# A change to a kernel

A Trainium2 kernel in Tile for eight cores. Each change is traced through the code before it is run; then its result is given, and at the end why.

## The inputs

From the reference program:

~~~python
kernel_name = 'mk_adj_resnorm_d1_adj_r2_68ea5c'
_drawn_inputs = setup_float32
def setup_float32(seed: int=0):
    np.random.seed(seed)
    _w = jnp.asarray
    def _rec_inputs():
        import jax
        import jax.numpy as jnp
        _gk = jax.random.key(0)
        x = -0.0005207 + 1.001 * jax.random.normal(jax.random.fold_in(_gk, 1), (4096, 128), jnp.float32)
        _a = jax.random.bernoulli(jax.random.fold_in(_gk, 2), 0.000976562, (4096, 4096))
        _a = jnp.logical_or(_a, jnp.eye(4096, dtype=bool))
        _af = _a.astype(jnp.float32)
        adj = _af
        return (x, adj)
    x, adj = _rec_inputs()
    def _L0_gnn_setup():
        import jax, jax.numpy as jnp
        import numpy as np
        N = 4096
        D_IN = 128
        D_OUT = 128
        key = jax.random.key(0)
        k_x, k_a, k_w, k_bias = jax.random.split(key, 4)
        x = jax.random.normal(k_x, (N, D_IN), dtype=jnp.float32)
        A_shape = jax.random.randint(k_a, (N, N), 0, 2).astype(jnp.float32)
        A_shape = A_shape.at[jnp.arange(N), jnp.arange(N)].set(1.0)
        lim = 1.0 / np.sqrt(D_IN)
        W = jax.random.uniform(k_w, (D_OUT, D_IN), jnp.float32, -lim, lim)
        bias = jax.random.uniform(k_bias, (D_OUT,), jnp.float32, -lim, lim)
        b = jnp.ones((1,), dtype=jnp.float32)
        return {'x': x, 'A_shape': A_shape, 'W': W, 'bias': bias, 'b': b}
    _L0_gnn_all = _L0_gnn_setup()
    _L0_gnn_in = {k: v for k, v in _L0_gnn_all.items() if k in ('W', 'bias', 'b')}
    del _L0_gnn_all
    return {'x': x, 'adj': adj, 'L0_gnn_W': _L0_gnn_in['W'], 'L0_gnn_bias': _L0_gnn_in['bias'], 'L0_gnn_b': _L0_gnn_in['b']}
def setup_float32(seed=0):
    import zlib
    import numpy as np
    out = dict(_drawn_inputs(seed))
    spreads = {}
    factors = {}
    for name, (base, spread) in spreads.items():
        noise = np.random.default_rng([zlib.crc32(name.encode()), seed]).standard_normal(out[name].shape)
        drawn = base * np.exp(spread * noise) if base else spread * noise
        out[name] = jnp.asarray(drawn.astype(out[name].dtype))
    for name, factor in factors.items():
        out[name] = (out[name] * factor).astype(out[name].dtype)
    return out
def setup_inputs():
    return {k: jnp.asarray(v).astype(jnp.bfloat16) for k, v in setup_float32(0).items()}
~~~

## The kernel

This version passes the check below.

~~~python
from contextlib import ExitStack
from concourse import bass, mybir
import concourse.masks as masks
from concourse.libnrt import PhysicalAddress, get_dma_mask_from_physical, logical_to_physical_core_id
F32 = mybir.dt.float32
BF = mybir.dt.bfloat16
ACT = mybir.ActivationFunctionType
ALU = mybir.AluOpType
N, D, P, B = 4096, 128, 128, 512
DW = D + 2
RAW = (1,)
POOL, SP = mybir.EngineType.Pool, mybir.EngineType.SP
def input_shard_spec():
    return {}
def _route(arm, rank):
    base = arm.logical - arm.logical % 8
    pa = PhysicalAddress.from_phys(logical_to_physical_core_id(base + rank, arm.node_id_4), node_id=arm.node_id_4)
    return pa
def _mask(src, dst):
    return get_dma_mask_from_physical(src.phys, dst.phys)
ORDER = """
S0 xc1 V0 R3 at4 xt3 xe3 R2 ta0 R4 tb0 S4 th4 ea0 xt2 va0 fa0 ex4 ha0 xe2 xt4 fb0 hb0 S1 eb0 th1 xe4 es0 e2_4 xc0
vb0 xc2 at5 e1_4 ex1 at1 e2_1 S2 et4 av4 th2 oj0 ex2 es4 oc0 X0 S5 et1 th5 oj4 e1_1 av1 es1 oc4 S3 ex5 at3 e2_2 xc3
th3 W0 oj1 et2 e2_5 S6 e1_5 ex3 X4 th6 at2 av5 ex6 oc1 es2 e2_3 oj2 e1_3 et3 oc2 es3 e2_6 S8 at6 xc4 th8 X2 oj3 et5
X1 oc3 av3 ok3 S7 es5 et6 od3 oj5 e1_2 W4 at7 es6 xb0 aw3 oc5 oj6 av2 X3 W1 e1_6 th7 ps0 W2 ex7 oc6 pq0 X5 av6 at8
e1_7 W3 ra1 ra0 av7 X6 wq0 aw2 aw6 ex8 aw4 e1_8 W5 ya0 pa0 ld0 ps1 we0 W6 pb0 aw1 aw5 pc0 pq1 rb1 pd0 aw8 rb0 pe0
yb0 pa1 pb1 pf0 rc0 pc1 pd1 qa0 qb0 pe1 mb1 pf1 rc1 qb1 sh0 qa1 sh1
""".split()
STEPS = [(1, 0), (2, 0), (3, 0), (4, 0), (1, 1), (2, 1), (3, 1), (0, 0), (0, 1)]
SENT = (1, 2, 3, 4)
EARLY = 1
def kernel(tc, ins, outs):
    nc = tc.nc
    x, adj, W, bias, b = ins["x"], ins["adj"], ins["L0_gnn_W"], ins["L0_gnn_bias"], ins["L0_gnn_b"]
    out = outs[0]
    pid = nc.sync.partition_id()
    off = [nc.sync.snap(((pid + k) % 8) * B) for k in range(5)]
    with (
        tc.sbuf_pool(name="const", bufs=1) as cp,
        tc.sbuf_pool(name="work", bufs=8) as wp,
        tc.psum_pool(name="ps_s", bufs=1) as ps_s,
        tc.psum_pool(name="ps_a", bufs=2) as ps_a,
        tc.psum_pool(name="ps_e", bufs=1) as ps_e,
        tc.psum_pool(name="ps_o", bufs=1) as ps_o,
        tc.manual_schedule(engines={mybir.EngineType.PE, mybir.EngineType.Activation, mybir.EngineType.DVE,
                                    mybir.EngineType.Pool, mybir.EngineType.SP}),
        ExitStack() as stack,
    ):
        bb = cp.tile([P, 1], BF, name="bb")
        wt = cp.tile([P, D], BF, name="wt")
        bias_b = cp.tile([P, D], BF, name="bias_b")
        xN = cp.tile([P, 4, DW], BF, name="xN")
        xq = {k: cp.tile([P, 4, D], BF, name=f"xq{k}") for k in range(5)}
        x1 = {k: cp.tile([P, 4, DW], BF, name=f"x1_{k}") for k in range(5)}
        xI = xq[0]
        xb = cp.tile([P, 4, D], BF, name="xb")
        aIJ = {k: cp.tile([P, 4, 256 if k == 4 else B], BF, name=f"aij{k}") for k in range(5)}
        aJI = {k: cp.tile([P, 4, 256 if k == 4 else B], BF, name=f"aji{k}") for k in (1, 2, 3, 4)}
        eps = cp.tile([P, 1], F32, name="eps")
        warm = cp.tile([P, B], BF, name="warm")
        idf = cp.tile([P, P], F32, name="idf")
        idb = cp.tile([P, P], BF, name="idb")
        bs = cp.tile([P, 1], F32, name="bs")
        rb = {k: cp.tile([P, 4 if k else 6], F32, name=f"rb{k}") for k in range(5)}
        def load_x(k):
            nc.sync.dma_start(out=xq[k][:].rearrange("p (a t) d -> p a (t d)", t=2),
                              in_=x[bass.ds(off[k], B), :].rearrange("(a p t) d -> p a (t d)", a=2, t=2))
        def load_ij(k):
            nc.sync.dma_start(
                out=aIJ[k][:],
                in_=adj[bass.ds(off[0], B), bass.ds(off[k], B)].rearrange("(t p) j -> p t j", p=P))
        def load_ij0(a):
            nc.sync.dma_start(
                out=aIJ[0][:, 2 * a:2 * a + 2],
                in_=adj[bass.ds(off[0] + 256 * a, 256), bass.ds(off[0], B)].rearrange("(t p) j -> p t j", p=P))
        def load_ji(k):
            for a in range(2):
                yield nc.sync.dma_start(
                    out=aJI[k][:, 2 * a:2 * a + 2],
                    in_=adj[bass.ds(off[k] + 256 * a, 256), bass.ds(off[0], B)].rearrange("(p t) j -> p t j", t=2))
        def load_x4():
            side = pid // 4
            off4.append(nc.sync.snap(off[4] + side * 256))
            off4.append(nc.sync.snap(off[4] + (1 - side) * 256))
            for a in range(2):
                nc.sync.dma_start(out=xq[4][:, 2 * a:2 * a + 2],
                                  in_=x[bass.ds(off4[a], 256), :].rearrange("(p t) d -> p t d", t=2))
        def load_ij4():
            for a in range(2):
                nc.sync.dma_start(
                    out=aIJ[4][:, 2 * a:2 * a + 2],
                    in_=adj[bass.ds(off[0] + 256 * a, 256), bass.ds(off4[a], 256)].rearrange("(t p) j -> p t j", p=P))
        def load_ji4():
            for a in range(2):
                nc.sync.dma_start(
                    out=aJI[4][:, 2 * a:2 * a + 2],
                    in_=adj[bass.ds(off4[a], 256), bass.ds(off[0] + 256 * a, 256)].rearrange("(p t) j -> p t j", t=2))
        off4 = []
        nc.scalar.preload_act_table(ACT.Sqrt)
        nc.scalar.dma_start(out=bb[:], in_=b[:].partition_broadcast(P))
        nc.gpsimd.memset(warm[:], 0.0)
        nc.gpsimd.memset(xN[:, :, D:DW], 1.0)
        for k in range(5):
            nc.gpsimd.memset(x1[k][:, :, D:DW], 1.0)
        nc.gpsimd.memset(eps[:], 1e-5)
        load_x(0)
        load_x(1)
        load_ij(1)
        load_x(2)
        load_x(3)
        load_x4()
        masks.make_identity(nc, idf[:])
        def warm_up(n):
            wps = ps_e.tile([P, B], F32, name="oj")
            for _ in range(n):
                nc.tensor.matmul(out=wps[:], lhsT=warm[:, 0:P], rhs=warm[:], start=True, stop=True)
        parts = [(k, a) for k in (1, 2, 3) for a in range(2)] + [(4, 0)]
        send = {p: cp.tile([P, 4 if p[0] == 4 else 2, DW], BF, name=f"send{p[0]}{p[1]}") for p in parts}
        recv = {p: cp.tile([P, 4 if p[0] == 4 else 2, DW], BF, name=f"recv{p[0]}{p[1]}") for p in parts}
        got = [cp.tile([P, 2, DW], BF, name=f"got{a}") for a in range(2)]
        def received(k, a):
            return recv[4, 0][:, 2 * a:2 * a + 2] if k == 4 else recv[k, a][:]
        every = cp.tile([P, 2, 8, 2 * D], BF, name="every")
        mine = cp.tile([P, 2, 2 * D], BF, name="mine")
        outv = out.rearrange("(r a p t) d -> p a r (t d)", r=8, a=2, t=2)
        cc = stack.enter_context(tc.collective(
            replica_groups=[list(range(8))],
            shared_outs=[rb[k][:] for k in (1, 2, 3, 4)] + [recv[p][:] for p in parts]
            + [every[:, 0], every[:, 1]], sems=13))
        warm_up(8)
        nc.vector.tensor_copy(out=idb[:], in_=idf[:])
        nc.vector.tensor_scalar(out=bs[:], in0=bb[:], scalar1=0.125, scalar2=None, op0=ALU.mult)
        ss = cp.tile([P, 4], F32, name="ss")
        nrm = cp.tile([P, 4], F32, name="nrm")
        rn = cp.tile([P, 4], F32, name="rn")
        junk = cp.tile([P, D], BF, name="junk")
        junk2 = cp.tile([P, 2, D], BF, name="junk2")
        xnI = cp.tile([P, 4, D], BF, name="xnI")
        xnq = {k: cp.tile([P, 4, D], BF, name=f"xnq{k}") for k in (1, 2, 3, 4) if k not in RAW}
        xnT = {k: cp.tile([P, 4, P], BF, name=f"xnT{k}") for k in range(1, 5)}
        ownT = cp.tile([P, B], BF, name="ownT")
        xnT[0] = ownT[:].rearrange("d (t q) -> d t q", q=P)
        wT = cp.tile([P, D], BF, name="wT")
        for t in (0, 1):
            nc.scalar.activation(out=junk[:], in_=xI[:, t], func=ACT.Square, accum_out=ss[:, t:t + 1])
            nc.vector.scalar_tensor_tensor(out=junk2[:, t], in0=xI[:, 2 + t], scalar=1.0, in1=xI[:, 2 + t],
                                           op0=ALU.mult, op1=ALU.mult, accum_out=ss[:, 2 + t:3 + t])
        nc.scalar.activation(out=nrm[:], in_=ss[:], func=ACT.Sqrt)
        nc.scalar.preload_act_table_set("exp_and_others")
        def raw_t(k, pool, tag):
            pt = pool.tile([P, 4, P], BF, name=tag)
            for t in range(4):
                nc.tensor.transpose(out=pt[:, t], in_=xq[k][:, t], identity=idb[:])
            return pt
        pt = {1: raw_t(1, ps_e, "oj")}
        T = {}
        def transposed_adj(n):
            k, half = STEPS[n]
            early = EARLY and STEPS[n] == (1, 1)
            T["at", n] = at = (ps_e if early else ps_a).tile([P, 8, P], BF, name="oj" if early else "at")
            for c in range(8):
                jt, it = (2 * half + c // 4, c % 4) if 1 <= k <= 3 else (c // 2, 2 * half + c % 2)
                if k == 4:
                    it = 2 * (c // 4) + c % 2
                col = 0 if k == 4 else 256 * (jt // 2)
                src = aIJ[k][:, it, col:col + 256].rearrange("p (q t) -> p t q", t=2)[:, jt % 2]
                nc.tensor.transpose(out=at[:, c], in_=src, identity=idb[:])
        nc.vector.reciprocal(out=rn[:], in_=nrm[:])
        pt0 = ps_a.tile([P, 4, P], BF, name="at")
        for t in range(4):
            nc.vector.tensor_scalar(out=xnI[:, t], in0=xI[:, t], scalar1=rn[:, t:t + 1], scalar2=None, op0=ALU.mult)
            nc.tensor.transpose(out=pt0[:, t], in_=xnI[:, t], identity=idb[:])
        nc.vector.tensor_copy(out=xnT[1][:], in_=pt[1][:])
        transposed_adj(0)
        nc.vector.tensor_copy(out=ownT[:].rearrange("d (t q) -> d t q", q=P), in_=pt0[:])
        nc.gpsimd.tensor_scalar(out=rb[0][:, 4:6], in0=rn[:, 0:2], scalar1=bs[:, 0:1], scalar2=None, op0=ALU.mult)
        ready = nc.gpsimd.tensor_scalar(out=rb[0][:, 0:4], in0=rn[:], scalar1=bs[:, 0:1], scalar2=None, op0=ALU.mult)
        for arm in tc.SwitchCoreId([POOL], n=128):
            for k in (1, 2, 3, 4):
                dst = _route(arm, (arm.logical - k) % 8)
                lo = 2 * (((arm.logical - k) % 8) // 4) if k == 4 else 0
                cc.remote_dma(rb[k][:], rb[0][:, lo:lo + 4], remote_sem=cc.sems[8 + k], pid=dst.pnc,
                              routing_id=dst.rid, dma_engine_mask=_mask(arm.pa, dst))
        for d in load_ji(1):
            tc.add_manual_dep(d.ins, ready.ins.name,
                              mybir.DependencyInfo(mybir.DependencyClass.Sync, mybir.DependencyReason.DATA),
                              reason="the sends go ahead of these loads")
        load_ij(2)
        nc.sync.dma_start(out=xN[:, :, 0:D], in_=x[bass.ds(off[0], B), :].rearrange("(t p) d -> p t d", p=P))
        list(load_ji(2))
        load_ij(3)
        list(load_ji(3))
        load_ij4()
        load_ji4()
        load_ij0(0)
        load_ij0(1)
        nc.sync.dma_start(out=wt[:], in_=W[:, :])
        nc.sync.dma_start(out=bias_b[:], in_=bias[:].partition_broadcast(P))
        def op_V(_):
            for arm in tc.SwitchCoreId([POOL], n=128):
                for k in (1, 2, 3, 4):
                    src = _route(arm, (arm.logical + k) % 8)
                    cc.wait_inc(cc.sems[8 + k], _mask(src, arm.pa).bit_count(), acquire=[rb[k][:]])
        def op_R(k):
            nc.gpsimd.tensor_tensor(out=xnq[k][:], in0=xq[k][:],
                                    in1=rb[k][:].unsqueeze(2).to_broadcast([P, 4, D]), op=ALU.mult)
        def op_xc(k):
            nc.gpsimd.tensor_copy(out=x1[k][:, :, 0:D], in_=xq[k][:])
        def op_xb(_):
            nc.gpsimd.tensor_tensor(out=xb[:], in0=xI[:], in1=bias_b[:].unsqueeze(1).to_broadcast([P, 4, D]),
                                    op=ALU.add)
        acc = [ps_o.tile([P, 2, DW], F32, name=f"acc{a}") for a in range(2)]
        first = [True, True]
        def accumulate(a, t, lhsT, rhs):
            nc.tensor.matmul(out=acc[a][:, t], lhsT=lhsT, rhs=rhs, start=first[a], stop=True, skip_group_check=True)
            first[a] = False
        def sym(k):
            return 1 <= k <= 3
        own_nat = ownT[:].rearrange("d (a t q) -> d a q t", a=2, t=2)
        def op_S(n):
            k, half = STEPS[n]
            s = ps_s.tile([P, 2, B], F32, name="s")
            T["s", n] = [s[:, 0], ps_e.tile([P, B], F32, name="et")[:]] if n == 0 else s
            for h in range(2):
                bank = T["s", n][h] if n == 0 else s[:, h]
                if sym(k):
                    nc.tensor.matmul(out=bank, lhsT=xnT[k][:, 2 * half + h], rhs=own_nat, start=True, stop=True)
                    continue
                for j in range(2):
                    nc.tensor.matmul(out=bank[:, j * 256:j * 256 + 256], lhsT=xnT[k][:, 2 * h + j],
                                     rhs=own_nat[:, h if k == 4 else half], start=(j == 0), stop=True,
                                     skip_group_check=True)
        def half_step(h):
            k, half = STEPS[0]
            tt = wp.tile([P, B], F32, name="tth")
            c = 2 * half + h
            nc.scalar.activation(out=tt[:], in_=T["s", 0][h], func=ACT.Tanh, scale=rb[k][:, c:c + 1])
            if h == 0:
                T["g", 0] = wp.tile([P, 2, B], BF, name="g")
            nc.scalar.activation(out=T["g", 0][:, h], in_=tt[:], func=ACT.Exp, scale=8.0)
        def half_e1(h):
            if h == 0:
                T["e1", 0] = wp.tile([P, 2 * B], BF, name="e1")
            nc.vector.tensor_tensor(out=T["e1", 0][:, h * B:(h + 1) * B], in0=T["g", 0][:, h],
                                    in1=T["at", 0][:, 4 * h:4 * h + 4].rearrange("p c q -> p (c q)"), op=ALU.mult)
        def half_av(h):
            k, half = STEPS[0]
            e1 = T["e1", 0][:].rearrange("p (c q t) -> p c t q", q=P, t=2)
            for a in range(2):
                for t in range(2):
                    accumulate(a, t, e1[:, 2 * h + a, t], x1[k][:, 2 * half + h])
        def half_e2(h):
            k, half = STEPS[0]
            if h == 0:
                T["e2", 0] = wp.tile([P, 2, B], BF, name="e2")
            nc.vector.tensor_tensor(out=T["e2", 0][:, h], in0=T["g", 0][:, h], in1=aJI[k][:, 2 * half + h],
                                    op=ALU.mult)
        def half_et(h):
            if h == 0:
                T["et", 0] = ps_e.tile([P, 2, 4, P], BF, name="et")
            for it in range(4):
                nc.tensor.transpose(out=T["et", 0][:, h, it], in_=T["e2", 0][:, h, it * P:(it + 1) * P],
                                    identity=idb[:])
        def op_th(n):
            k, half = STEPS[n]
            s = T.pop(("s", n))
            T["tt", n] = tt = wp.tile([P, 2, B], F32, name="tt")
            if k in RAW:
                for h in range(2):
                    c = 2 * half + h
                    nc.scalar.activation(out=tt[:, h], in_=s[:, h], func=ACT.Tanh, scale=rb[k][:, c:c + 1])
            else:
                nc.scalar.activation(out=tt[:], in_=s[:], func=ACT.Tanh, scale=1.0 if k else bs[:, 0:1])
        def op_ex(n):
            tt = T.pop(("tt", n))
            T["g", n] = g = wp.tile([P, 2, B], BF, name="g")
            nc.scalar.activation(out=g[:], in_=tt[:], func=ACT.Exp, scale=8.0)
        def op_e1_(n):
            at = T.pop(("at", n))
            T["e1", n] = e1 = wp.tile([P, 2 * B], BF, name="e1")
            nc.vector.tensor_tensor(out=e1[:], in0=T["g", n][:].rearrange("p h q -> p (h q)"),
                                    in1=at[:].rearrange("p c q -> p (c q)"), op=ALU.mult)
        def first_use(n, a):
            k, half = STEPS[n]
            e1 = T["e1", n][:].rearrange("p (c q t) -> p c t q", q=P, t=2)
            for c in range(4 if k == 0 else 2):
                jt, col = (2 * half + c, 2 * c + a) if sym(k) else (c, c)
                if k == 4:
                    jt = col = 2 * a + c
                for t in range(2):
                    accumulate(a, t, e1[:, col, t], x1[k][:, jt])
        def op_av(n):
            first_use(n, 0)
        def op_aw(n):
            first_use(n, 1)
        def op_e2_(n):
            k, half = STEPS[n]
            T["e2", n] = e2 = wp.tile([P, 2, B], BF, name="e2")
            adj_ji = aJI[k][:].rearrange("p (a t) i -> p a (t i)", a=2) if k == 4 else aJI[k][:, 2 * half:2 * half + 2]
            nc.vector.tensor_tensor(out=e2[:], in0=T["g", n][:], in1=adj_ji, op=ALU.mult)
        def op_et(n):
            e2 = T.pop(("e2", n))
            T["et", n] = et = ps_e.tile([P, 2, 4, P], BF, name="et")
            for h in range(2):
                for it in range(4):
                    nc.tensor.transpose(out=et[:, h, it], in_=e2[:, h, it * P:(it + 1) * P], identity=idb[:])
        def op_es(n):
            et = T.pop(("et", n))
            T["ets", n] = ets = wp.tile([P, 2, 4, P], BF, name="ets")
            nc.vector.tensor_copy(out=ets[:].rearrange("p h t q -> p (h t q)").bitcast(F32),
                                  in_=et[:].rearrange("p h t q -> p (h t q)").bitcast(F32))
        def op_oj(n):
            if STEPS[n][0] == 4:
                return quadrant_oj(n, 0)
            ets = T.pop(("ets", n))
            T["oj", n] = oj = ps_e.tile([P, 2, DW], F32, name="oj")
            for h in range(2):
                for it in range(4):
                    nc.tensor.matmul(out=oj[:, h], lhsT=ets[:, h, it], rhs=xN[:, it],
                                     start=(h == 0 and it == 0), stop=True, skip_group_check=True)
        def quadrant_oj(n, a):
            T["oj", n] = oj = ps_e.tile([P, 2, DW], F32, name="oj")
            for h in range(2):
                for it in range(2):
                    nc.tensor.matmul(out=oj[:, h], lhsT=T["ets", n][:, a, 2 * h + it], rhs=xN[:, 2 * a + it],
                                     start=(h == 0 and it == 0), stop=True, skip_group_check=True)
        def op_oc(n, h=0):
            nc.vector.tensor_copy(out=send[STEPS[n]][:, 2 * h:2 * h + 2], in_=T.pop(("oj", n))[:])
        def op_xt(k):
            T["xt", k] = pt = ps_a.tile([P, 4, P], BF, name="at")
            for q in range(4):
                nc.tensor.transpose(out=pt[:, q], in_=(xq if k in RAW else xnq)[k][:, q], identity=idb[:])
        def op_xe(k):
            nc.vector.tensor_copy(out=xnT[k][:, 0:4], in_=T.pop(("xt", k))[:])
        def op_wq(_):
            T["wq"] = pt = ps_a.tile([P, P], BF, name="at")
            nc.tensor.transpose(out=pt[:], in_=wt[:], identity=idb[:])
        def op_we(_):
            nc.vector.tensor_copy(out=wT[:], in_=T.pop("wq")[:])
        y = []
        def prefill(a):
            if a == 0:
                t = ps_e.tile([P, 2, D], F32, name="et")
                y.append([t[:, 0], t[:, 1]])
                nc.tensor.matmul(out=t[:].rearrange("p q d -> p (q d)"), lhsT=idb[:],
                                 rhs=xb[:, 0:2].rearrange("p q d -> p (q d)"), start=True, stop=True,
                                 skip_group_check=True)
                return
            y.append([ps_e.tile([P, D], F32, name="oj")[:], ps_s.tile([P, D], F32, name="s")[:]])
            for q in range(2):
                nc.tensor.matmul(out=y[1][q], lhsT=idb[:], rhs=xb[:, 2 + q], start=True, stop=True,
                                 skip_group_check=True)
        rs = cp.tile([P, 2, 2], F32, name="rs")
        st = cp.tile([P, 4, 6], F32, name="st")
        mv = cp.tile([P, 4, 2], F32, name="mv")
        ve = cp.tile([P, 2, 2], F32, name="ve")
        rstd = cp.tile([P, 2, 2], F32, name="rstd")
        nb = cp.tile([P, 2, 2], F32, name="nb")
        def op_pa(a):
            nc.vector.reciprocal(out=rs[:, a], in_=acc[a][:, :, D])
            T["u", a] = u = wp.tile([P, 2, D], BF, name="u")
            nc.vector.tensor_tensor(out=u[:], in0=acc[a][:, :, 0:D],
                                    in1=rs[:, a].unsqueeze(2).to_broadcast([P, 2, D]), op=ALU.mult)
        def op_pb(a):
            T["up", a] = up = ps_a.tile([P, 2, P], BF, name="at")
            for q in range(2):
                nc.tensor.transpose(out=up[:, q], in_=T["u", a][:, q], identity=idb[:])
        def op_pc(a):
            T["uT", a] = uT = wp.tile([P, 2, P], BF, name="uT")
            nc.vector.tensor_copy(out=uT[:], in_=T["up", a][:])
        def op_pd(a):
            for q in range(2):
                nc.tensor.matmul(out=y[a][q], lhsT=T["uT", a][:, q], rhs=wT[:], start=False,
                                 stop=True, skip_group_check=True)
        def op_pe(a):
            for q in range(2):
                nc.vector.bn_stats(out=st[:, 2 * a + q], in_=y[a][q])
            for q in range(2):
                nc.vector.bn_aggr(out=mv[:, 2 * a + q], in_=st[:, 2 * a + q])
        def op_ld(_):
            nc.scalar.preload_act_table(ACT.Sqrt)
        def op_pf(a):
            nc.scalar.activation(out=ve[:, a], in_=mv[:, 2 * a:2 * a + 2, 1], func=ACT.Sqrt, bias=eps[:])
        def recip_std(a):
            nc.vector.reciprocal(out=rstd[:, a], in_=ve[:, a])
            if a == 0:
                nc.vector.scalar_tensor_tensor(out=nb[:, a], in0=mv[:, 2 * a:2 * a + 2, 0], scalar=-1.0,
                                               in1=rstd[:, a], op0=ALU.mult, op1=ALU.mult)
        yc = cp.tile([P, D], F32, name="yc")
        def centre():
            nc.vector.tensor_scalar(out=yc[:], in0=y[1][1], scalar1=mv[:, 3, 0:1], scalar2=None, op0=ALU.subtract)
        def norm(a, q):
            to = mine[:, a, q * D:(q + 1) * D]
            if a == 1 and q == 0:
                nc.vector.tensor_scalar(out=to, in0=y[a][q], scalar1=mv[:, 2 * a + q, 0:1],
                                        scalar2=rstd[:, a, q:q + 1], op0=ALU.subtract, op1=ALU.mult)
            elif a == 1:
                nc.scalar.activation(out=to, in_=yc[:], func=ACT.Copy, scale=rstd[:, a, q:q + 1])
            else:
                nc.scalar.activation(out=to, in_=y[a][q], func=ACT.Identity, scale=rstd[:, a, q:q + 1],
                                     bias=nb[:, a, q:q + 1])
        def op_X(n):
            p = STEPS[n]
            sem = cc.sems[parts.index(p)]
            for arm in tc.SwitchCoreId([POOL], n=128):
                rk = arm.logical % 8
                dst = _route(arm, (rk + p[0]) % 8)
                pieces = [(recv[p][:], send[p][:])]
                if p[0] == 4:
                    g = rk // 4
                    pieces = [(recv[p][:, 2 * (h ^ g):2 * (h ^ g) + 2], send[p][:, 2 * h:2 * h + 2]) for h in range(2)]
                for to, src in pieces:
                    cc.remote_dma(to, src, remote_sem=sem, pid=dst.pnc, routing_id=dst.rid,
                                  dma_engine_mask=_mask(arm.pa, dst))
        def op_W(n):
            p = STEPS[n]
            for arm in tc.SwitchCoreId([POOL], n=128):
                src = _route(arm, (arm.logical - p[0]) % 8)
                cc.wait_inc(cc.sems[parts.index(p)], _mask(src, arm.pa).bit_count() * (2 if p[0] == 4 else 1),
                            acquire=[recv[p][:]])
        def add_on_pool(a, i):
            nc.gpsimd.tensor_tensor(out=got[a][:], in0=received(SENT[0], a) if i == 1 else got[a][:],
                                    in1=received(SENT[i], a), op=ALU.add)
        def add_recv(i, a):
            src = received(SENT[3], a) if i else got[a][:]
            for t in range(2):
                accumulate(a, t, idb[:], src[:, t])
        def ship(a):
            for arm in tc.SwitchCoreId([POOL, SP], n=128):
                rk = arm.logical % 8
                if rk:
                    dst = _route(arm, 0)
                    cc.remote_dma(every[:, a, rk], mine[:, a], remote_sem=cc.sems[7 + a],
                                  pid=dst.pnc, routing_id=dst.rid, dma_engine_mask=_mask(arm.pa, dst))
                else:
                    tot = sum(_mask(_route(arm, s), arm.pa).bit_count() for s in range(1, 8))
                    cc.wait_inc(cc.sems[7 + a], tot, acquire=[every[:, a]])
                    nc.sync.dma_start(out=outv[:, a, 0], in_=mine[:, a])
                    nc.sync.dma_start(out=outv[:, a, 1:8], in_=every[:, a, 1:8])
        fns = dict(va=lambda _: half_av(0), vb=lambda _: half_av(1), ta=lambda _: half_step(0), tb=lambda _: half_step(1), ea=lambda _: half_e1(0),
                   eb=lambda _: half_e1(1), fa=lambda _: half_e2(0), fb=lambda _: half_e2(1),
                   ha=lambda _: half_et(0), hb=lambda _: half_et(1), mb=lambda _: centre(),
                   S=op_S, rc=recip_std, qa=lambda a: norm(a, 0), qb=lambda a: norm(a, 1), sh=ship, th=op_th, ex=op_ex, at=transposed_adj, e1_=op_e1_, av=op_av, aw=op_aw, e2_=op_e2_, et=op_et,
                   es=op_es, oj=op_oj, oc=op_oc, xt=op_xt, xe=op_xe, X=op_X, W=op_W, ps=lambda a: add_on_pool(a, 1), pq=lambda a: add_on_pool(a, 2), pr=lambda a: add_on_pool(a, 3), xb=op_xb,
                   ok=lambda n: quadrant_oj(n, 1), od=lambda n: op_oc(n, 1),
                   ra=lambda k: add_recv(k, 0), rb=lambda k: add_recv(k, 1), ya=prefill,
                   yb=lambda _: prefill(1), pa=op_pa, pb=op_pb, pc=op_pc, pd=op_pd, pe=op_pe, pf=op_pf,
                   ld=op_ld, xc=op_xc, R=op_R, V=op_V, wq=op_wq, we=op_we)
        for tok in ORDER:
            cut = -1
            fns[tok[:cut]](int(tok[cut:]))
~~~

## The check

Each version is built for the chip and then run in the instruction-level simulator with its race detector on. The run must end, and the outputs must be finite and agree with the reference within bounds. A version can fail by a data race, a semaphore race, a deadlock, NaN or inf, wrong values, a read of memory that it has not written, or a refusal by the build. The simulator fills memory that was never written with NaN and refuses most reads of bytes that still belong to an earlier tile. Tile gives a tile its slot at its first write; tiles of one tag take their slots in the order in which the code first writes them, while other ready work may be reordered; a deadlock over slots is found when the kernel is built.

## Change 1, to the kernel above

~~~diff
--- before.py
+++ after.py
@@ -19,12 +19,12 @@
 def _mask(src, dst):
     return get_dma_mask_from_physical(src.phys, dst.phys)
 ORDER = """
-S0 xc1 V0 R3 at4 xt3 xe3 R2 ta0 R4 tb0 S4 th4 ea0 xt2 va0 fa0 ex4 ha0 xe2 xt4 fb0 hb0 S1 eb0 th1 xe4 es0 e2_4 xc0
-vb0 xc2 at5 e1_4 ex1 at1 e2_1 S2 et4 av4 th2 oj0 ex2 es4 oc0 X0 S5 et1 th5 oj4 e1_1 av1 es1 oc4 S3 ex5 at3 e2_2 xc3
-th3 W0 oj1 et2 e2_5 S6 e1_5 ex3 X4 th6 at2 av5 ex6 oc1 es2 e2_3 oj2 e1_3 et3 oc2 es3 e2_6 S8 at6 xc4 th8 X2 oj3 et5
-X1 oc3 av3 ok3 S7 es5 et6 od3 oj5 e1_2 W4 at7 es6 xb0 aw3 oc5 oj6 av2 X3 W1 e1_6 th7 ps0 W2 ex7 oc6 pq0 X5 av6 at8
-e1_7 W3 ra1 ra0 av7 X6 wq0 aw2 aw6 ex8 aw4 e1_8 W5 ya0 pa0 ld0 ps1 we0 W6 pb0 aw1 aw5 pc0 pq1 rb1 pd0 aw8 rb0 pe0
-yb0 pa1 pb1 pf0 rc0 pc1 pd1 qa0 qb0 pe1 mb1 pf1 rc1 qb1 sh0 qa1 sh1
+S0 ta0 at4 tb0 xc1 S4 V0 R2 R3 xt2 R4 ea0 fa0 xe2 va0 fb0 ha0 th4 eb0 xt3 hb0 xe3 xt4 S1 xc4 ex4 xc2 es0 xe4 at1 at5
+e1_4 vb0 th1 e2_4 ex1 av4 S2 et4 th2 e2_1 es4 oj0 oc0 aw4 S3 e1_1 et1 oj4 X0 xb0 ex2 e2_2 es1 th3 at2 S5 ex3 oc4
+e1_2 xc3 et2 es2 W0 oj1 th5 oc1 at3 ex5 S6 e2_3 e1_5 oj2 et3 th6 oc2 es3 e2_5 ex6 at6 S7 oj3 X1 aw2 X4 et5 av5 oc3
+xc0 th7 e2_6 es5 ok3 X2 S8 W1 od3 ex7 th8 et6 X3 oj5 ps0 e1_3 es6 av2 at7 W2 oc5 pq0 ya0 e1_7 oj6 X5 av3 av1 wq0 av7
+oc6 ra0 W3 e1_6 ra1 av6 we0 at8 pa0 X6 aw6 ex8 aw3 pb0 rb1 aw1 e1_8 ld0 aw5 W5 pc0 W4 pd0 aw8 ps1 pe0 W6 pq1 rb0 pa1
+pf0 yb0 pb1 rc0 pc1 qa0 pd1 pe1 qb0 mb1 pf1 sh0 rc1 qb1 qa1 sh1
 """.split()
 STEPS = [(1, 0), (2, 0), (3, 0), (4, 0), (1, 1), (2, 1), (3, 1), (0, 0), (0, 1)]
 SENT = (1, 2, 3, 4)
~~~

### Trace

1. The diff has one hunk: it permutes `ORDER`. No function, shape or operand changes. Moves that touch shared state:
 - `ta0`, `tb0` (ScalarE, reading `s`, `et` and `rb[1]`) now precede `V0` (the Pool wait on sems 9 to 12).
 - `at`, `xt`, `wq`, `pb` on PSUM tag "at" (two slots).
 - `oj`/`ok`, `et` and `S` on the one-slot tags.
 - `av`/`aw` on `acc`; `X`/`W` on sems 0 to 6; `ps`/`pq`/`ra`/`rb` on `got` and `recv`.

2. One-slot tag "s": S0, S4, S1, S2, S3, S5, S6, S7, S8, yb. The readers in between are ta0, th4, th1, th2, th3, th5, th6, th7, th8. Each stands before the next writer. Closed.

3. Tag "oj": at4 (early) is read by `e1_4` before oj0; then oc0, oc4, oc1, oc2, oc3, od3, oc5, oc6 each stand before the next `oj`, `ok3` or `yb0`. Tag "et": after S0's second bank, `tb0` precedes `ha0`; then es0, es4, es1, es2, es3, es5, es6 precede et4, et1, et2, et3, et5, et6, ya0. Both close.

4. Tag "at", two slots: pt0, at0, xt2, xt3, xt4, at1, at5, at2, at3, at6, at7, wq, at8, pb0, pb1. at3 is written while at5 still lives, since `e1_5` comes later. Can that block? at2 was released by `e1_2`, ahead of at3. Even if rotation gave at3 the slot of at5, `e1_5` needs S5, th5, ex5, oc1 and e2_3, none of which depends on at3. At at7, `e1_3` has passed; at wq, `e1_7`; at at8, `e1_6` and `we0`; at pb1, `pc0`. No cycle.

5. Are all sums in before the epilogue? For `acc[0]`: va0, vb0, av4, av5, av2, av3, av1, av7, ra0, ra1, av6, then `pa0`. For `acc[1]`: aw4, aw2, aw6, aw3, rb1, aw1, aw5, aw8, rb0, then `pa1`, with the two half steps filling both. Each use follows its `e1` and its `xc`: xc4 before av3, xc3 before av2, xc0 before av7. Complete.

6. Exchange: X0 follows oc0, X3 follows od3, and W0 to W6 each follow their own X. `ps0` follows W0 and W1, `pq0` follows W2, `ra1` follows W3, `ps1` follows W4 and W5, `pq1` follows W6. These waits still guard their reads.

7. Now the scalars. `half_step` runs `nc.scalar.activation(out=tt[:], in_=T["s", 0][h], func=ACT.Tanh, scale=rb[k][:, c:c + 1])` with `k, half = STEPS[0]`, so k=1: h=0 reads `rb[1][:, 0:1]` and h=1 reads `rb[1][:, 1:2]`. Who writes those bytes? No local compute does; only `rb[0]` is written locally. Each core's `cc.remote_dma(rb[k][:], rb[0][:, lo:lo + 4], remote_sem=cc.sems[8 + k], ...)` fills the peer's `rb[k]`. Arrival is known only through `cc.wait_inc(cc.sems[8 + k], ..., acquire=[rb[k][:]])` in `op_V`.

8. Does anything else order `ta0` behind that arrival? The new order is `S0 ta0 at4 tb0 xc1 S4 V0`. `ta0` depends on S0, whose operands are `xnT[1]` and `ownT`; k=1 is raw, made from local `xq[1]`. at0 and the loads are local too. The core's own sends go to other cores and say nothing of what the peer sent. The Trainium skill's DMA page makes the full completion count the evidence that data has landed. No such wait stands before the two Tanh reads.

9. Could Tile draw the edge from `V0` back to `ta0`? Dependencies come from access history in code order, and the acquire comes afterwards. At most it makes `V0` wait for the earlier reads, which leaves the peer's write free to land before, during or after them. `th4`, `th1` and the `R` operations: `th4` reads `rb[1]` but stands after `V0`, as do R2, R3 and R4. Only ta0 and tb0 are exposed.

10. Tail: `ld0` follows ex8, `pf0` precedes `rc0`, `rc0` precedes `qa0`, `mb1`, `pf1` and `rc1` precede `qb1`, and `sh0` follows qa0 and qb0. Nothing is wrong there.

11. Forecast: the fault is the pair of ScalarE reads of `rb[1]` unordered with the peer's remote write. The missing order holds on every schedule, so a data race is expected first. If the read runs before the bytes land, it meets unwritten memory and the same fault could show as an unwritten read or NaN; that depends on timing, so it ranks second.

Verdict before the run: it fails with a data race (chance of passing: 4 in 100).

### Result

The version read memory that it had not written, or went out of bounds.

~~~text
concourse.bass_interp.WorkerFailure: Worker process crashed during simulation: 1 (exit code 1), 2 (exit code 1), 3 (exit code 1), 4 (exit code 1), 5 (exit code 1), 6 (exit code 1), 7 (exit code 1)
Worker 1 raised RuntimeError: Attempt to read data for sbuf tensor rb1_146 (id: 36) accessed memory that's uninitialized
(The other workers' errors are in this exception's `raised`, and on stderr.)
~~~

## Trying a fix

Steps 7 to 9 found this fault. Worker 1's uninitialized `rb1_146` is `rb[1]`, which `ta0` and `tb0` read ahead of `V0`. A repair must declare the arrival before both Tanh reads. Moving `V0` alone does so and keeps the rest of the permutation.

~~~diff
--- before.py
+++ after.py
@@ -20,5 +20,5 @@
     return get_dma_mask_from_physical(src.phys, dst.phys)
 ORDER = """
-S0 ta0 at4 tb0 xc1 S4 V0 R2 R3 xt2 R4 ea0 fa0 xe2 va0 fb0 ha0 th4 eb0 xt3 hb0 xe3 xt4 S1 xc4 ex4 xc2 es0 xe4 at1 at5
+S0 V0 ta0 at4 tb0 xc1 S4 R2 R3 xt2 R4 ea0 fa0 xe2 va0 fb0 ha0 th4 eb0 xt3 hb0 xe3 xt4 S1 xc4 ex4 xc2 es0 xe4 at1 at5
 e1_4 vb0 th1 e2_4 ex1 av4 S2 et4 th2 e2_1 es4 oj0 oc0 aw4 S3 e1_1 et1 oj4 X0 xb0 ex2 e2_2 es1 th3 at2 S5 ex3 oc4
 e1_2 xc3 et2 es2 W0 oj1 th5 oc1 at3 ex5 S6 e2_3 e1_5 oj2 et3 th6 oc2 es3 e2_5 ex6 at6 S7 oj3 X1 aw2 X4 et5 av5 oc3
~~~

With `V0` first, `acquire=[rb[k][:]]` makes both Tanh reads wait for the peers' counts. The sends stand before `ORDER`, so no cycle between cores arises. Every other wait still follows its send and precedes its reader, and the slot orders of "at", "oj", "et" and "s" close. The remaining risk is a second fault in the long permutation that the early stop hid; it weighs little. Chance of passing: 90 in 100.

The patched version passed the check.

The run confirms that the unwritten read is gone and that the permuted order passes with this one token moved. It shows neither which of `ta0` and `tb0` read too early, nor anything of a chip, on which the patched version was not run. The patch cures the fault: both Tanh reads wait for the peer's count. It gives up only the late place of `V0`; no other printed read of a received buffer precedes its wait.

## Why change 1 failed

The deciding rule is a settled tool fact: `cc.wait_inc(..., acquire=[rb[k][:]])` executes nothing itself and makes this core's later accesses of `rb[k]` wait for the count, not its earlier ones. Before the change, `V0` stood ahead of `ta0` and `tb0` in `ORDER`, which protected both reads.

A chip could be harmed too (not run): by the Trainium skill's DMA page only the full count proves that data has landed, so the scale could be stale bytes.

The trace in hindsight. Steps 7 and 8 reached the cause. Step 11 chose the wrong symptom: "a data race is expected first", with the unwritten read ranked second as a matter of timing. It never compared the two paths. Nothing local writes `rb[1]`, so a read before arrival meets unwritten bytes. Apart from `rb[1]` itself, S0 and `ta0` use only local data, while the arrival needs the peer's `ready` computation and then a remote transfer, so an early read was likely.

Step 1 calls `V0` a Pool wait, and step 9 says that it could "wait for the earlier reads"; by the settled fact the default call itself executes nothing and binds later accesses.

The orders in steps 2 to 6 and 10 recount correctly, and the pass of the patched version agrees with them.

To carry over. When reordering operations around a declared arrival, check that every read that needs the received data comes after the buffer's `acquire=` in code order. If nothing local has written that buffer, an early read that needs only local data is likely to show as an unwritten read before any race report.
